# A change to a kernel

A Trainium2 kernel in raw Bass. Each change is traced through the code before it is run; then its result is given, and at the end why.

## The inputs

From the reference program:

~~~python
kernel_name = 'mk_gnn_resnorm_d4_gnn_r32_95d23c'
~~~

The reference program's inputs, by name, type and shape:

~~~text
x: float32 [3125, 128]
src: int32 [100000]
dst: int32 [100000]
L0_gnn_W1: float32 [128, 256]
L0_gnn_b1: float32 [128]
L0_gnn_g1: float32 [128]
L0_gnn_be1: float32 [128]
L0_gnn_W2: float32 [128, 128]
L0_gnn_b2: float32 [128]
L0_gnn_g2: float32 [128]
L0_gnn_be2: float32 [128]
L1_gnn_W_fwd: float32 [128, 128]
L1_gnn_b_fwd: float32 [128]
L1_gnn_W_bwd: float32 [128, 128]
L1_gnn_b_bwd: float32 [128]
L2_gnn_Wi: float32 [128, 128]
L2_gnn_bi: float32 [128]
L2_gnn_A: float32 [128, 128]
L2_gnn_Wp: float32 [128, 130]
L3_gnn_Wq: float32 [128, 128]
L3_gnn_bq: float32 [128]
L3_gnn_Wk: float32 [128, 128]
L3_gnn_bk: float32 [128]
L3_gnn_Wv: float32 [128, 128]
L3_gnn_bv: float32 [128]
L3_gnn_Wo: float32 [128, 128]
L3_gnn_bo: float32 [128]
~~~

## The kernel

This version passes the check below. Parts that the changes do not touch are left out, as marked.

~~~python
import concourse.bass as bass
from concourse import mybir
from contextlib import ExitStack
P = 128
N = 3125
NB = -(-N // P)
NP = NB * P
E = 100000
GE = 512
NG = -(-E // GE)
EP = NG * GE
NT = EP // P
UE = 2 * GE
NU = EP // UE
PE_EDGES = 256
NPAIR = EP // PE_EDGES
# ... lines 17 to 24 left out
CW = 400
NC = NP // CW
BANK = 512
CHUNKS = [(c, min(BANK, NP - c)) for c in range(0, NP, BANK)]
H = 8
HD = P // H
QUADS = 2
HQ = H // QUADS
HW = 32
QK_SLOTS = ((0, 0), (0, 1), (1, 0), (1, 1), (0, 2), (2, 0))
KQK = len(QK_SLOTS) * HD
# ... lines 36 to 40 left out
EXP_BITS = 0x7F800000
EXP_ONE = 1 << 23
PAIR0 = 512
# ... lines 44 to 50 stand in the diff
    ALU = mybir.AluOpType
    ACT = mybir.ActivationFunctionType
    AX = mybir.AxisListType
    ds = bass.ds
    a_table = nc.dram_tensor("a_table", (NP, 2 * P), f16).ap()
    a_edges = nc.dram_tensor("a_edges", (NG, P, 2 * GE), f16).ap()
    r1_edges = nc.dram_tensor("r1_edges", (P, EP), f32).ap()
    c_parts = nc.dram_tensor("c_parts", (2 * NP, NP), bf16).ap()
    dst_half = nc.dram_tensor("dst_half", (WP, EP // WP), f16).ap()
# ... lines 60 to 67 left out
    dst_flat = dst_half.rearrange("(o a) e -> o (a e)", o=1)
# ... lines 69 to 72 left out
    with ctx:
        def sem(name):
            return ctx.enter_context(nc.semaphore(name))
        at = [-(-nc.sbuf_base // 64) * 64]
        size = {f32: 4, i32: 4, bf16: 2, f16: 2}
        def sb(name, shape, dt):
            n = size[dt]
            for s in shape[1:]:
                n *= s
            t = nc.alloc_sbuf_tensor_at(name, shape, dt, offset=at[0])
            at[0] += -(-n // 64) * 64
            assert at[0] <= nc.sbuf_usable_end, (name, at[0])
            return t
# ... lines 86 to 89 left out
        W = {n: sb(n, [P, a.shape[1]], f32) for n, a in ins.items() if n[0] == "W"}
        V = {n: sb(n, [P, 1], f32) for n, a in ins.items() if n[0] == "v"}
        identf = sb("identf", [P, P], f32)
        identb = sb("identb", [P, P], bf16)
        meanf = sb("meanf", [P, P], f32)
# ... lines 95 to 98 left out
        iota = sb("iota", [P, NP], f16)
# ... lines 100 to 102 left out
        nodec = sb("nodec", [P, NB], f32)
# ... lines 104 to 112 left out
        dst_c = sb("dst_c", [P, NT], f32)
        unit_tab = sb("unit_tab", [1, 4, NU], i32)
        block_tab = sb("block_tab", [1, 4, NWIN], i32)
        parts_tab = sb("parts_tab", [1, 8], i32)
        vec = sb("vec", [P, 32], f32)
        col_b = sb("col_b", [P, 4], bf16)
        col_f = sb("col_f", [P, 8], f32)
        row3 = sb("row3", [3, GE], bf16)
# ... lines 121 to 134 stand in the diff
        def below_top():
            assert at[0] <= top, at[0]
        at[0] = top
# ... lines 138 to 140 left out
        at[0] = base
# ... lines 142 to 156 left out
        at[0] = after_gather
# ... lines 158 to 167 left out
        at[0] = after_gather
        hT = sb("hT", [P, NP], f32)
        after_h = at[0]
        c_ring = sb("c_ring", [P, RING, NP], bf16)
        after_ring = at[0]
        below_top()
        at[0] = after_h
        a_in = sb("a_in", [P, 2, UE // P, 2, P], f16)
        at[0] = after_h
        r1_in = sb("r1_in", [P, 2, UE], f32)
        stats = sb("stats", [P, NG, 6], f32)
        w2s = sb("w2s", [P, P], f32)
        w2t = sb("w2t", [P, P], f32)
        shared = at[0]
        r1 = sb("r1", [P, 2, UE], f32)
# ... lines 183 to 194 stand in the diff
        hp = sb("hp", [P, 2, NP], f16)
        at[0] = after_ring
        hn = sb("hn", [P, NP], f32)
        nd = sb("nd", [P, NB, 3], f32)
        below_top()
        at[0] = base
        selh = sb("selh", [H, P], f32)
        bv_bc = sb("bv_bc", [P, P], f32)
        qp = sb("qp", [P, HQ, NP], bf16)
        kp = sb("kp", [P, HQ, NP], bf16)
# ... lines 205 to 208 left out
        at[0] = attn
# ... lines 210 to 217 left out
        at[0] = attn
# ... lines 219 to 222 left out
        at[0] = z_at
        pw = sb("pw", [P, 4, 2 * CW], f32)
        psum = ctx.enter_context(nc.psum_tensor("psum", [P, 8 * BANK], f32))
        def bank(j, n=BANK):
            return psum[:, j * BANK:j * BANK + n]
        done = {e: sem(f"{e}_stages") for e in ("sp", "pool", "act", "dve", "pe")}
        loaded = sem("loaded")
        step = {e: sem(f"{e}_steps") for e in ("act", "dve", "pe", "pool")}
        held = {e: sem(f"{e}_held") for e in ("act", "dve", "pe", "pool", "sp")}
        steps = dict.fromkeys(step, 0)
        passed = dict.fromkeys(done, 0)
# ... lines 234 to 240 stand in the diff
                 "qk_scaled m_rows_psum ex_ready pw_free o_stored o_ready pv_taken sc_psum h_parts "
                 "one_ready deg_psum deg_taken visit_free visit_ready w2_ready agg_ready agg_sum weff_ready "
                 "hT_next s_free s_psum m_parts_ready attn_ready attn_psum wo_psum out_psum").split()
        S = {n: sem(n) for n in names}
        gathered = [sem(f"gathered{s}") for s in range(4)]
        a_staged = [sem(f"a_staged{s}") for s in range(4)]
        gat_free = [sem(f"gat_free{s}") for s in range(4)]
        a_loaded = [sem(f"a_loaded{s}") for s in range(2)]
        dst_loaded = [sem(f"dst_loaded{s}") for s in range(2)]
        dst_used = [sem(f"dst_used{s}") for s in range(2)]
        r1_stored = [sem(f"r1_stored{s}") for s in range(2)]
        r1_loaded = [sem(f"r1_loaded{s}") for s in range(2)]
        h2_psum = {n: sem(f"h2_psum{n}") for n in (3, 4)}
        h2_taken = {n: sem(f"h2_taken{n}") for n in (3, 4)}
        packed = sem("packed")
        mask_loaded = [sem(f"mask_loaded{r}") for r in range(RING)]
        c_stored = [sem(f"c_stored{r}") for r in range(ROWS)]
        full_loaded = [sem(f"full_loaded{r}") for r in range(3)]
        c_loaded = [sem(f"c_loaded{s}") for s in range(RING)]
        S["c_used"] = sem("c_used")
        def after(eng, s, n):
            if not (isinstance(n, int) and n <= 0):
                eng.wait_ge(s, n)
        def hold(name, eng, s, n):
            eng.wait_ge(s, n)
            eng.sem_inc(held[name], 1)
        def unit(eng, g):
            word = eng.value_load(unit_tab[0:1, 3, ds(g, 1)], min_val=0, max_val=(VISIT0 + NB * NU) * 1024)
            def number(value, least, most):
                return nc.s_assert_within(eng.snap(value), least, most)
            return (number(word & 31, 0, NB - 1), number((word >> 5) & 31, 1, NB),
                    number(word >> 10, 0, VISIT0 + NB * NU))
# ... lines 273 to 292 left out
        def root_act(act, to, of, bias):
            n = roots["act"] = roots["act"] + 1
            act.wait_ge(S["root_asked"], n)
            nc.scalar.activation(to, of, ACT.Sqrt, bias=bias).then_inc(S["root_made"], 1)
# ... lines 297 to 324 left out
        def norm_dve(dve):
# ... lines 326 to 328 left out
            nc.vector.tensor_tensor(y[:, :], y[:, :], psum[:, 0:NP], ALU.subtract).then_inc(S["ln_dve"], 1)
# ... lines 330 to 335 left out
        def _(sp):
            sp.dma_start(x[:, 0:N], ins["xT"]).then_inc(loaded, 16)
            for name in list(W) + list(V):
                sp.dma_start((W if name in W else V)[name][:, :], ins[name]).then_inc(loaded, 16)
# ... lines 340 to 348 left out
            for a in range(2):
                sp.dma_start(pair_bc[:, a, :],
                             pairs_flat[a:a + 1, :].broadcast_to([NWIN, NPAIR])).then_inc(S["rows_back"], 16)
# ... lines 352 to 389 left out
            def fetch_r1(i):
                for s in range(2):
                    after(sp, h2_psum[4], 2 * i + s - 1)
                    sp.dma_start(r1_in[:, s, :], r1_edges[:, ds((2 * i + s) * UE, UE)]).then_inc(r1_loaded[s], 16)
# ... lines 394 to 407 left out
            sp.dma_start(bv_bc[:, :], ins["v_bv"].rearrange("p o -> o p").broadcast_to([P, P])).then_inc(S["bv_back"], 16)
# ... lines 409 to 414 left out
            for quad in range(QUADS):
# ... lines 416 to 422 left out
                for hh in range(HQ):
                    sp.dma_start(kp[KQK:KQK + 3, hh, :], m_rows[3 * hh:3 * hh + 3, :]).then_inc(S["m_rows_stored"], 16)
# ... lines 425 to 442 left out
            for b in range(NB):
                rows = min(P, N - b * P)
                sp.wait_ge(S["out_sb"], b + 1)
                sp.dma_start(out[b * P:b * P + rows, :], y[0:rows, b * P:(b + 1) * P]).then_inc(S["out_stored"], 16)
            sp.wait_ge(S["out_stored"], 16 * NB)
        @block.gpsimd
        def _(pool):
# ... lines 450 to 476 left out
            g.iota(iota[:, :], pattern=[[1, NP]], base=-CENTER, channel_multiplier=0,
                   allow_small_or_imprecise_dtypes=True).then_inc(S["consts_ready"], 1)
# ... lines 479 to 482 left out
            def gather(i):
                for s in range(4):
                    after(pool, gat_free[s], i)
                    after(pool, gathered[(s + 2) % 4], 64 * i + (64 if s >= 2 else 0))
                    g.tensor_copy(gidx[:, s, :], src_i[:, ds(16 * i + 4 * s, 4)]).then_inc(S["row_sb"], 1)
# ... lines 488 to 496 left out
            for n in range(4, 7):
                stage_start("pool", pool)
                if n == 4:
                    pool.wait_ge(S["bn2_ready"], 1)
                    pool.sem_inc(S["agg_added"], VISIT0)
                    def add_sums(i):
                        for s in range(2):
                            first, end, before = unit(pool, 2 * i + s)
                            with pool.Fori(first, end) as b:
                                hold("pool", pool, S["agg_taken"], before + b + 1)
                                hold("pool", pool, S["agg_added"], before + b)
                                g.tensor_tensor(y[:, ds(b * P, P)], y[:, ds(b * P, P)], visit_sum[:, :], ALU.add
                                                ).then_inc(S["agg_added"], 1)
# ... lines 510 to 514 left out
            stepped("pool", pool, g.affine_select(out=selh[:, :], in_=selh[:, :], compare_op=ALU.is_ge, fill=0.0,
                                                  base=0, pattern=[[1, P]], channel_multiplier=-HD))
            stepped("pool", pool, g.affine_select(out=selh[:, :], in_=selh[:, :], compare_op=ALU.is_ge, fill=0.0,
                                                  base=HD - 1, pattern=[[-1, P]], channel_multiplier=HD))
            stepped("pool", pool, g.memset(qp[KQK:P, :, :], 1.0))
            stepped("pool", pool, g.memset(vaug[:, :, :, :], 0.0))
            g.memset(vaug[:, :, :, HD:HD + 1], 1.0).then_inc(S["vaug_ready"], 1)
            stage_end("pool", pool, None)
            for quad in range(QUADS):
                stage_start("pool", pool)
                with pool.Fori(0, NB // RING) as i:
                    for r in range(RING):
                        hold("pool", pool, mask_loaded[r], 16 * i + 16 + quad * (16 * NB // RING))
                        g.tensor_scalar(mask[:, r, :], mask[:, r, :], 0.0, MASKED, ALU.is_equal,
                                        ALU.mult).then_inc(S["mask_ready"], 1)
# ... lines 530 to 536 left out
        def _(act):
# ... lines 538 to 540 left out
            a.activation(squares[:, :], W["W1"][:, :], ACT.Square, accum_out=ab_norms[:, 1:2]
                         ).then_inc(S["squares_ready"], 1)
            act.wait_ge(S["squares_psum"], 1)
            a.activation(ab_norms[:, :], bank(5, 2), ACT.Sqrt, scale=float(P)).then_inc(S["norms_ready"], 1)
            act.wait_ge(S["prep_ready"], 3)
            for b in range(NB):
                act.wait_ge(S["ab_ready"], b + 1)
                o = (b % 4) * BANK
                a.activation(a_parts[:, b, 0, :], psum[:, o:o + P], ACT.Copy, scale=ab_up[:, 0:1].bitcast(f32))
                a.activation(b_parts[:, 0, b * P:(b + 1) * P], psum[:, o + P:o + 2 * P], ACT.Copy,
                             scale=ab_up[:, 0:1].bitcast(f32)).then_inc(S["ab_high"], 1)
            act.wait_ge(S["ab_high"], NB)
# ... lines 553 to 565 stand in the diff
            def evict(i, q):
                w = 4 * i + q
                before = act.value_load(block_tab[0:1, 2, ds(w, 1)], min_val=PAIR0 - NPAIR, max_val=PAIR0 + NWIN * NPAIR)
                end = act.value_load(block_tab[0:1, 1, ds(w, 1)], min_val=1, max_val=NPAIR)
                act.wait_ge(S["slot_free"], before + end + PAIRS)
# ... lines 571 to 625 left out
            root_act(act, q2[:, :], q2[:, :], 0.0)
            root_act(act, dd[:, :], dd[:, :], 0.0)
            with act.Fori(2, steps_act) as i:
                load_rows(i)
            stage_end("act", act, None)
            stage_start("act", act)
            def fetch(i, s):
                after(act, S["h1_psum"], 2 * i + (s - 1))
                for n in (2 * s, 2 * s + 1):
                    act.wait_ge(a_staged[n], 16 * i + 16)
                act.dma_start(a_in[:, s, :, :, :].rearrange("p (o k) m f -> p o (k m f)", o=2),
                              a_edges[ds(4 * i + 2 * s, 2)].rearrange("o p e -> p o e")).then_inc(a_loaded[s], 16)
                after(act, dst_used[s], i)
                act.dma_start(dst_bc[:, s, :], dst_flat[:, ds((2 * i + s) * UE, UE)].broadcast_to([P, UE])
                              ).then_inc(dst_loaded[s], 16)
            for s in range(2):
                fetch(0, s)
            root_act(act, vec[:, 3:4], vec[:, 3:4], eps1[:, 0:1])
            act.wait_ge(S["bn1_ready"], 1)
            def relu1(i, s):
                after(act, h2_psum[3], 2 * i + s - 1)
                after(act, r1_stored[s], 16 * i)
                act.wait_ge(S["h1_psum"], 2 * i + s + 1)
                a.activation(r1[:, s, :], psum[:, s * UE:(s + 1) * UE], ACT.Relu, scale=vec[:, 4:5],
                             bias=vec[:, 5:6]).then_inc(S["r1_made"], 1)
            def keep_r1(i, s):
                hold("act", act, S["r1_made"], 2 * i + s + 1)
                act.dma_start(r1_edges[:, ds((2 * i + s) * UE, UE)], r1[:, s, :]).then_inc(r1_stored[s], 16)
            def unit_act(i, more):
                for s in range(2):
                    relu1(i, s)
                    if more:
                        fetch(i + 1, s)
                    keep_r1(i, s)
            unit_act(0, True)
            with act.Fori(1, NU // 2 - 1) as i:
                unit_act(i, True)
            unit_act(NU // 2 - 1, False)
            for s in range(2):
                act.wait_ge(r1_stored[s], 16 * (NU // 2))
            stage_end("act", act, None)
            stage_start("act", act)
            root_act(act, vec[:, 3:4], vec[:, 3:4], eps1[:, 0:1])
            act.wait_ge(S["w2_psum"], 1)
            a.activation(w2s[:, :], bank(6, P), ACT.Copy)
            for k in range(GE // P):
                last = a.activation(row3[:, k * P:(k + 1) * P], bank(7)[0:3, 0:P], ACT.Copy)
            last.then_inc(S["bn2_ready"], 1)
# ... lines 674 to 686 stand in the diff
            relu2(0, 1)
            take_sums(0, 0)
            with act.Fori(1, NU // 2) as i:
# ... lines 690 to 696 left out
            def messages(q, width, scales):
                for b in range(NB):
                    act.wait_ge(S["node_psum"], q * NB + b + 1)
                    for m, (to, factor) in enumerate(scales):
                        o = (b % 4) * BANK + m * P
                        last = a.activation(to[:, b * P:(b + 1) * P], psum[:, o:o + P], ACT.Copy,
                                            scale=nd[:, b, factor:factor + 1])
# ... lines 704 to 711 left out
            a.activation(y[:, :], y[:, :], ACT.Relu, bias=vec[:, 8:9]).then_inc(S["gcn_relu"], 1)
# ... lines 713 to 716 left out
            a.activation(hT[:, :], psum[:, 0:NP], ACT.Relu, bias=V["v_bi"][:, 0:1]).then_inc(S["hT_ready"], 1)
            for k in range(GNN_LAYERS):
                messages(1 + k, P, ((hn, 2),))
                act.wait_ge(S["asym_psum"], k + 1)
                a.activation(y[:, :], psum[:, 0:NP], ACT.Relu).then_inc(S["asym_taken"], 1)
# ... lines 722 to 732 left out
            a.activation(z[:, :], psum[:, 0:NP], ACT.Identity, bias=V["v_bk"][:, 0:1]).then_inc(S["qk_scaled"], 1)
            stage_end("act", act, None)
            for quad in range(QUADS):
# ... lines 736 to 748 left out
                def sums_out(j):
                    act.wait_ge(S["pw_free"], j * pairs + (2 + quad * NC) * pairs)
                    after(act, S["o_stored"], 16 * (j + quad * NC))
                    a.activation(o_sb[:, :], bank(6, CW), ACT.Copy).then_inc(S["o_ready"], 1)
                    hold("act", act, S["o_ready"], j + 1 + quad * NC)
                    act.sem_inc(S["pv_taken"], 1)
                    act.dma_start(head_sums[quad, :, ds(j * CW, CW)], o_sb[:, :]).then_inc(S["o_stored"], 16)
# ... lines 756 to 775 left out
        def _(dve):
            v = nc.vector
            def do(i):
                stepped("dve", dve, i)
# ... lines 780 to 792 left out
            def split_messages(whole, taken):
                for i in range(NB // RING):
                    if taken is not None:
                        dve.wait_ge(S["node_taken"], taken + (i + 1) * RING)
                    at = slice(i * RING * P, (i + 1) * RING * P)
# ... lines 798 to 825 left out
            dve.wait_ge(S["norms_ready"], 1)
# ... lines 827 to 842 left out
            dve.wait_ge(S["consts_ready"], 1)
# ... lines 844 to 875 left out
            do(v.tensor_scalar(wtmp[:, 1, :], identf[:, :], vec[:, 9:10], None, ALU.mult))
            do(v.tensor_tensor(weff[:, :], weff[:, :], wtmp[:, 1, :], ALU.add))
            dve.sem_inc(S["weff_ready"], 1)
            dve.wait_ge(S["norms_ready"], 2)
            do(v.tensor_scalar(bound[:, 0:1], norms4[:, 3:4], NORM, None, ALU.mult))
# ... lines 881 to 887 stand in the diff
            do(v.tensor_scalar(scale_down[:, :], expo[:, :], float(-14 * EXP_ONE), None, ALU.add))
            do(v.tensor_scalar(W["Wfb"][:, :], W["Wfb"][:, :], scale_up[:, 0:1].bitcast(f32), None, ALU.mult))
            do(v.tensor_scalar(weff[:, :], weff[:, :], scale_up[:, 1:2].bitcast(f32), None, ALU.mult))
# ... lines 891 to 904 left out
            def window(eng, w):
                first = eng.value_load(block_tab[0:1, 0, ds(w, 1)], min_val=0, max_val=NPAIR - 2)
                end = eng.value_load(block_tab[0:1, 1, ds(w, 1)], min_val=2, max_val=NPAIR)
                before = eng.value_load(block_tab[0:1, 2, ds(w, 1)], min_val=PAIR0 - NPAIR, max_val=PAIR0 + NWIN * NPAIR)
                return first, end, before
            def low_counts(w, q):
                dve.wait_ge(S["evicted"], w + 1)
                v.tensor_tensor(c_lo[:, q, :], c_sum[:, q, :], c_hi[:, q, :], ALU.subtract).then_inc(S["lo_made"], 1)
            def count_four(i):
                for q in range(4):
                    w = 4 * i + q
                    first, end, before = window(dve, w)
# ... lines 917 to 984 left out
            def count(g, k, s, last=GE):
                dve.wait_ge(h2_psum[3], k + 1)
                for half, n in ((0, GE), (1, last)):
                    i = v.bn_stats(stats[:, ds(2 * g + half, 1), :].rearrange("p o s -> p (o s)"),
                                   bank(4 + 2 * s + half, n))
                i.then_inc(h2_taken[3], 1)
            def pass1(i):
                for s in range(2):
                    g = 2 * i + s
                    first, end, before = unit(dve, g)
                    hold("dve", dve, dst_loaded[s], 16 * i + 16)
                    with dve.Fori(first, end) as b:
                        dve.wait_ge(S["visit_free"], before + b + 1)
                        v.tensor_scalar(oht[:, ds((before + b) & 1, 1), :].rearrange("p o e -> p (o e)"),
                                        dst_bc[:, s, :], nodec[:, ds(b, 1)], None,
                                        ALU.is_equal).then_inc(S["visit_ready"], 1)
                    after(dve, dst_used[s], i)
                    v.memset(vec[:, 30 + s:31 + s], 0.0).then_inc(dst_used[s], 1)
                    if not isinstance(i, int):
                        count(2 * i + (s - 2), 2 * i + s - 2, s)
            dve.sem_inc(S["visit_ready"], VISIT0)
            pass1(0)
            with dve.Fori(1, NU // 2) as i:
                pass1(i)
            count(NU - 2, NU - 2, 0)
            count(NU - 1, NU - 1, 1, LAST)
            stage_end("dve", dve, None)
            stage_start("dve", dve)
# ... lines 1013 to 1052 stand in the diff
            split_messages(hn, 0)
            dve.wait_ge(S["agg_sum"], 1)
            do(v.scalar_tensor_tensor(y[:, :], psum[:, 0:NP], scale_down[:, 0:1].bitcast(f32), dd[:, :],
# ... lines 1056 to 1091 left out
            dve.wait_ge(S["vaug_ready"], 1)
# ... lines 1093 to 1099 left out
            for quad in range(QUADS):
# ... lines 1101 to 1105 left out
                with dve.Fori(0, NB // RING) as i:
                    for r in range(RING):
                        hold("dve", dve, S["mask_ready"], i * RING + r + 1 + quad * NB)
                        for n in range(halves):
# ... lines 1110 to 1112 left out
                            v.tensor_tensor_reduce(
# ... lines 1114 to 1116 left out
                                scale=1.0, scalar=-3e38, op0=ALU.add, op1=ALU.max,
# ... lines 1118 to 1163 left out
            for b in range(NB):
                dve.wait_ge(S["out_psum"], b + 1)
                v.tensor_copy(y[:, b * P:(b + 1) * P], bank(b % 4, P)).then_inc(S["out_sb"], 1)
        @block.tensor
        def _(pe):
            t = nc.tensor
            pe.wait_ge(loaded, 16 * len(ins))
            pe.wait_ge(S["squares_ready"], 1)
            t.matmul(bank(5, 2), meanf[:, :], ab_norms[:, :], start=True, stop=True).then_inc(S["squares_psum"], 1)
            for b in range(NB):
                after(pe, S["ab_taken"], b - 3)
                o = (b % 4) * BANK
# ... lines 1176 to 1183 stand in the diff
            for half in range(2):
                t.matmul(bank(6 + half, HALF)[0:4, :], zerosb[:, 0:4], zerosb[:, 0:HALF], start=True, stop=True)
            def window_pe(w):
                first = pe.value_load(block_tab[0:1, 0, ds(w, 1)], min_val=0, max_val=NPAIR - 2)
                end = pe.value_load(block_tab[0:1, 1, ds(w, 1)], min_val=2, max_val=NPAIR)
# ... lines 1189 to 1208 left out
            def count_four_pe(i):
                for q in range(4):
                    w = 4 * i + q
                    first, end, before = window_pe(w)
# ... lines 1213 to 1224 left out
            def aggregate(q, parts, messages=None):
                def chunk(i):
                    if messages is not None:
                        pe.wait_ge(S["h_parts"], i + (1 + messages * (2 * NB // RING)))
                    for r in range(RING):
                        pe.wait_ge(c_loaded[r], steps_pe * (16 * q) + (i * 16 + 16))
                        first = r * P if isinstance(i, int) else (i % RING) * (RING * P) + r * P
# ... lines 1232 to 1272 left out
            pe.wait_ge(S["deg_taken"], 2)
            aggregate(0, [b_parts[:, m, :] for m in range(2)])
            pe.drain().then_inc(S["deg_psum"], 1)
            stage_end("pe", pe, None)
            stage_start("pe", pe)
            pe.sem_inc(S["visit_free"], VISIT0 + 2)
            def layer1(i, s):
                first, end, before = unit(pe, 2 * i + s)
                after(pe, S["r1_made"], 2 * i + s - 1)
                pe.wait_ge(a_loaded[s], 16 * i + 16)
                for k in range(UE // P):
                    for m in range(2):
                        t.matmul(psum[:, s * UE + k * P:s * UE + (k + 1) * P], a_in[:, s, k, m, :], identb[:, :],
                                 start=(k % (GE // P) == 0 and m == 0), stop=True, skip_group_check=True)
                with pe.Fori(first, end) as b:
                    pe.wait_ge(S["visit_ready"], before + b + 1)
                    for m in range(2):
                        for half in range(2):
                            last = t.matmul(bank(2 * s + half), b_parts[:, m, ds(b * P, P)],
                                            oht[:, ds((before + b) & 1, 1), half * GE:(half + 1) * GE
                                                ].rearrange("p o e -> p (o e)"),
                                            start=False, stop=True, skip_group_check=True)
                    last.then_inc(S["visit_free"], 1)
                t.matmul(bank(2 * s, 1), zerosb[:, 0:P], zerosb[:, 0:1], start=False, stop=True,
                         skip_group_check=True).then_inc(S["h1_psum"], 1)
            def layer2(i, s):
                pe.wait_ge(S["r1_made"], 2 * i + s + 1)
                after(pe, h2_taken[3], 2 * i + s - 1)
                for half in range(2):
                    last = t.matmul(bank(4 + 2 * s + half), W["W2T"][:, :], r1[:, s, half * GE:(half + 1) * GE],
                                    start=True, stop=True)
                last.then_inc(h2_psum[3], 1)
            layer1(0, 0)
            layer1(0, 1)
            layer2(0, 0)
            with pe.Fori(1, NU // 2) as i:
                layer1(i, 0)
                layer2(i + -1, 1)
                layer1(i, 1)
                layer2(i, 0)
            layer2(NU // 2 - 1, 1)
            stage_end("pe", pe, None)
            stage_start("pe", pe)
            pe.wait_ge(S["w2_ready"], 1)
# ... lines 1317 to 1326 stand in the diff
                    last = t.matmul(psum[:, s * UE + k * P:s * UE + (k + 1) * P], r1_in[:, s, k * P:(k + 1) * P],
                                    w2s[:, :], start=False, stop=True, skip_group_check=True)
# ... lines 1329 to 1343 stand in the diff
            layer2_rows(0, 0)
            layer2_rows(0, 1)
            sum_edges(0, 0)
            with pe.Fori(1, NU // 2) as i:
                layer2_rows(i, 0)
                sum_edges(i + -1, 1)
# ... lines 1350 to 1359 stand in the diff
            for b in range(NB):
                last = t.matmul(bank(7)[:, 3 * b:3 * b + 3], hT[:, b * P:(b + 1) * P], identf[:, 0:3],
                                start=True, stop=True)
            last.then_inc(S["nd_psum"], 1)
            node_rows(0, x, W["Wfb"], 2 * P)
# ... lines 1365 to 1396 left out
            for quad in range(QUADS):
# ... lines 1398 to 1400 left out
                with pe.Fori(0, NB) as b:
                    for n in range(halves):
                        hold("pe", pe, S["s_free"], b * halves + n + 1 + quad * NB * halves)
                        for c in range(4):
                            last = t.matmul(bank((n % 2) * 4 + c, CW), kp[0:KQK, n // 2, ds(b * P, P)],
# ... lines 1406 to 1411 stand in the diff
                                       m_parts[:, b, :, :].rearrange("p h m -> p (h m)"), identf[:, :])
                last.then_inc(S["m_rows_psum"], 1)
# ... lines 1414 to 1454 left out
            for b in range(NB):
                after(pe, S["out_sb"], b - 3)
                t.transpose(bank(b % 4, P), x[:, b * P:(b + 1) * P], identf[:, :]).then_inc(S["out_psum"], 1)
# ... lines 1458 to 1461 left out
def kernel(**inputs):
# ... lines 1463 to 1501 left out
    for name, array in laid.items():
        array = _np.ascontiguousarray(array)
        arrays[f"in_{name}"] = array
        ins[name] = nc.dram_tensor(f"in_{name}", array.shape, _mybir.dt.from_np(array.dtype), kind="ExternalInput").ap()
# ... lines 1506 to 1509 left out
~~~

## The check

Each version is built for the chip and then run in the instruction-level simulator with its race detector on. The run must end, and the outputs must be finite and agree with the reference within bounds. A version can fail by a data race, a semaphore race, a deadlock, NaN or inf, wrong values, a read of memory that it has not written, or a refusal by the build. The simulator fills memory that was never written with NaN and refuses most reads of bytes that still belong to an earlier tile.

## Change 1, to the kernel above

~~~diff
--- before.py
+++ after.py
@@ -44,7 +44,7 @@
 VISIT0 = 64
 RING = 5
 PAIRS = 4
-OHD = 4
+FILL = 6
 ROWS = 4
 def gnn(nc, ins, out):
     f32, bf16, f16, i32 = mybir.dt.float32, mybir.dt.bfloat16, mybir.dt.float16, mybir.dt.int32
@@ -121,14 +121,14 @@
         weff = sb("weff", [P, P], f32)
         wtmp = sb("wtmp", [P, 4, P], f32)
         squares = sb("squares", [P, 2 * P], f32)
-        norms4 = sb("norms4", [P, 6], f32)
+        norms4 = sb("norms4", [P, 4], f32)
         ab_norms = sb("ab_norms", [P, 2], f32)
         ab_up = sb("ab_up", [P, 1], i32)
         ab_down = sb("ab_down", [P, 1], i32)
-        bound = sb("bound", [P, 3], f32)
-        expo = sb("expo", [P, 3], i32)
-        scale_up = sb("scale_up", [P, 3], i32)
-        scale_down = sb("scale_down", [P, 3], i32)
+        bound = sb("bound", [P, 2], f32)
+        expo = sb("expo", [P, 2], i32)
+        scale_up = sb("scale_up", [P, 2], i32)
+        scale_down = sb("scale_down", [P, 2], i32)
         degs = sb("degs", [4, SUB], f32)
         base = at[0]
         top = nc.sbuf_usable_end // 64 * 64 - 3 * NP * 4
@@ -183,12 +183,9 @@
         dst_bc = sb("dst_bc", [P, 2, UE], f16)
         oht = sb("oht", [P, 2, UE], bf16)
         below_top()
-        at[0] = base
-        u = sb("u", [P, 2, UE // P, 2, P], f16)
-        ohd = sb("ohd", [P, OHD, UE // P, P], f16)
-        dst_h = sb("dst_h", [P, NT], f16)
-        assert at[0] <= after_h
         at[0] = shared
+        u = sb("u", [P, 2, UE], f32)
+        ohd = sb("ohd", [P, 2, UE], f32)
         visit_sum = sb("visit_sum", [P, P], f32)
         below_top()
         at[0] = base
@@ -234,7 +231,7 @@
         names = ("root_asked root_made ln_dve ln_psum ln_sq prep_ready rows_back "
                  "windows_back ab_high ab_taken a_stored over1_ready over_back h1_psum bv_back "
                  "qk_parts_ready qk_stored mask_used m_rows_ready m_rows_stored sums_back out_sb "
-                 "out_stored consts_ready row_sb r1_made bn2_ready agg_added agg_taken low_ready sums_ready sums_turned vaug_ready mask_ready "
+                 "out_stored consts_ready row_sb r1_made bn2_ready agg_added agg_taken vaug_ready mask_ready "
                  "pw_ready ab_ready slot_free evicted lo_made deg_used degs_taken  over_ready halves_psum halves_taken "
                  "bn1_ready w2_psum agg_done agg_psum node_psum node_taken nd_psum nd_sb gcn_sum gcn_relu "
                  "weff_abs squares_ready squares_psum norms_ready asym_ready hT_psum hT_ready asym_psum asym_taken delta_ready tanh_ready bq_ready qk_psum "
@@ -553,13 +550,12 @@
             act.wait_ge(S["weff_ready"], 1)
             a.activation(wtmp[:, 0, :], weff[:, :], ACT.Abs, accum_out=vec[:, 9:10]).then_inc(S["weff_abs"], 1)
             act.wait_ge(S["weff_ready"], 2)
-            for k, (of, n) in enumerate(((weff, P), (W["WiT"], P), (V["v_bi"], 1), (W["Wfb"], 2 * P),
-                                             (V["v_g2"], 1), (V["v_be2"], 1))):
+            for k, (of, n) in enumerate(((weff, P), (W["WiT"], P), (V["v_bi"], 1), (W["Wfb"], 2 * P))):
                 after(act, S["squares_ready"], k and k + 1)
                 a.activation(squares[:, 0:n], of[:, 0:n], ACT.Square, accum_out=norms4[:, k:k + 1]
                              ).then_inc(S["squares_ready"], 1)
             act.wait_ge(S["squares_psum"], 2)
-            a.activation(norms4[:, :], bank(5, 6), ACT.Sqrt, scale=float(P)).then_inc(S["norms_ready"], 1)
+            a.activation(norms4[:, :], bank(5, 4), ACT.Sqrt, scale=float(P)).then_inc(S["norms_ready"], 1)
             act.wait_ge(S["norms_ready"], 2)
             stage_end("act", act, None)
             stage_start("act", act)
@@ -674,13 +670,12 @@
             def relu2(i, s):
                 after(act, S["agg_done"], 2 * i + s - 1)
                 act.wait_ge(h2_psum[4], 2 * i + s + 1)
-                a.activation(u[:, s, :, 0, :], psum[:, s * UE:(s + 1) * UE].rearrange("p (k f) -> p k f", f=P), ACT.Relu
-                             ).then_inc(h2_taken[4], 1)
+                a.activation(u[:, s, :], psum[:, s * UE:(s + 1) * UE], ACT.Relu).then_inc(h2_taken[4], 1)
             def take_sums(i, s):
                 first, end, before = unit(act, 2 * i + s)
                 with act.Fori(first, end) as b:
                     act.wait_ge(S["agg_added"], before + b)
-                    act.wait_ge(S["agg_psum"], before + b + OHD)
+                    act.wait_ge(S["agg_psum"], before + b + 2)
                     a.activation(visit_sum[:, :], bank(4, P), ACT.Copy).then_inc(S["agg_taken"], 1)
             act.sem_inc(S["agg_taken"], VISIT0)
             relu2(0, 0)
@@ -881,7 +876,6 @@
             do(v.scalar_tensor_tensor(bound[:, 1:2], norms4[:, 1:2], NORM, norms4[:, 2:3], ALU.mult, ALU.add))
             do(v.tensor_scalar(bound[:, 1:2], bound[:, 1:2], float(GNN_LAYERS), NORM, ALU.add, ALU.mult))
             do(v.tensor_tensor(bound[:, 1:2], bound[:, 1:2], norms4[:, 0:1], ALU.mult))
-            do(v.scalar_tensor_tensor(bound[:, 2:3], norms4[:, 4:5], E ** 0.5, norms4[:, 5:6], ALU.mult, ALU.add))
             do(v.tensor_scalar(bound[:, :], bound[:, :], 2.0 ** -60, 2.0 ** 60, ALU.max, ALU.min))
             do(v.tensor_single_scalar(expo[:, :], bound[:, :].bitcast(i32), EXP_BITS, op=ALU.bitwise_and))
             do(v.tensor_scalar(scale_up[:, :], expo[:, :], -1.0, float(268 * EXP_ONE), ALU.mult, ALU.add))
@@ -1013,40 +1007,28 @@
             dve.wait_ge(h2_taken[3], NU)
             do(v.bn_aggr(vec[:, 2:4], stats[:, :, :].rearrange("p g s -> p (g s)")))
             batch_norm(V["v_g2"][:, 0:1], V["v_be2"][:, 0:1], V["v_b2"][:, 0:1], 6)
-            do(v.tensor_copy(dst_h[:, :], dst_c[:, :]))
-            do(v.tensor_scalar(vec[:, 6:8], vec[:, 6:8], scale_up[:, 2:3].bitcast(f32), None, ALU.mult))
             do(v.tensor_scalar(w2t[:, :], W["W2"][:, :], vec[:, 6:7], None, ALU.mult))
             split_col(vec[:, 7:8])
             do(v.memset(y[:, :], 0.0))
             dve.sem_inc(S["w2_ready"], 1)
             dve.sem_inc(S["agg_ready"], VISIT0)
-            def low_part(i, s):
-                dve.wait_ge(h2_taken[4], 2 * i + s + 1)
-                v.scalar_tensor_tensor(u[:, s, :, 1, :], psum[:, s * UE:(s + 1) * UE].rearrange("p (k f) -> p k f", f=P),
-                                       0.0, u[:, s, :, 0, :], ALU.max, ALU.subtract).then_inc(S["low_ready"], 1)
-            def one_hot_rows(i, s):
-                g = 2 * i + s
-                first, end, before = unit(dve, g)
-                low_part(i, s)
-                with dve.Fori(first, end) as b:
-                    dve.wait_ge(S["agg_psum"], before + b)
-                    v.tensor_tensor(ohd[:, ds((before + b) & (OHD - 1), 1), :, :].rearrange("p o k d -> p (o k) d"),
-                                    iota[:, ds(b * P, P)].rearrange("p (o d) -> p o d", o=1).broadcast_to([P, UE // P, P]),
-                                    dst_h[:, ds(g * (UE // P), UE // P)].rearrange("p (k o) -> p k o", o=1
-                                                                                   ).broadcast_to([P, UE // P, P]),
-                                    ALU.is_equal).then_inc(S["agg_ready"], 1)
             def pass2(i):
                 for s in range(2):
-                    one_hot_rows(i, s)
+                    g = 2 * i + s
+                    first, end, before = unit(dve, g)
+                    with dve.Fori(first, end) as b:
+                        dve.wait_ge(S["agg_psum"], before + b)
+                        for k in range(UE // P):
+                            last = v.tensor_scalar(ohd[:, ds((before + b) & 1, 1), k * P:(k + 1) * P
+                                                       ].rearrange("p o e -> p (o e)"), iota[:, ds(b * P, P)],
+                                                   dst_c[:, ds(g * (UE // P) + k, 1)], None, ALU.is_equal)
+                        last.then_inc(S["agg_ready"], 1)
             pass2(0)
             with dve.Fori(1, NU // 2) as i:
                 pass2(i)
             first, end, before = unit(dve, NU - 1)
             dve.wait_ge(S["agg_added"], before + end)
-            dve.sem_inc(S["sums_ready"], 1)
-            dve.wait_ge(S["sums_turned"], 1)
-            do(v.scalar_tensor_tensor(y[:, :], psum[:, 0:NP], scale_down[:, 2:3].bitcast(f32), x[:, :],
-                                      ALU.mult, ALU.add))
+            do(v.tensor_tensor(y[:, :], y[:, :], x[:, :], ALU.add))
             norm_dve(dve)
             stage_start("dve", dve)
             do(v.tensor_tensor(vec[:, 8:9], V["v_bf"][:, 0:1], V["v_bb"][:, 0:1], ALU.add))
@@ -1176,8 +1158,8 @@
                 t.matmul(psum[:, o:o + 2 * P], z[:, b * P:(b + 1) * P], W["W1"][:, :],
                          start=True, stop=True).then_inc(S["ab_ready"], 1)
             pe.wait_ge(S["consts_ready"], 1)
-            pe.wait_ge(S["squares_ready"], 7)
-            t.matmul(bank(5, 6), meanf[:, :], norms4[:, :], start=True, stop=True).then_inc(S["squares_psum"], 1)
+            pe.wait_ge(S["squares_ready"], 5)
+            t.matmul(bank(5, 4), meanf[:, :], norms4[:, :], start=True, stop=True).then_inc(S["squares_psum"], 1)
             stage_end("pe", pe, None)
             stage_start("pe", pe)
             pe.sem_inc(S["slot_free"], PAIR0 + PAIRS)
@@ -1317,10 +1299,10 @@
             t.transpose(bank(6, P), w2t[:, :], identf[:, :])
             t.transpose(bank(7)[0:3, 0:P], col_f[:, 0:3], identf[:, :]).then_inc(S["w2_psum"], 1)
             pe.wait_ge(S["bn2_ready"], 1)
-            pe.sem_inc(S["agg_psum"], VISIT0 + OHD - 1)
+            pe.sem_inc(S["agg_psum"], VISIT0 + 1)
             def layer2_rows(i, s):
                 pe.wait_ge(r1_loaded[s], 16 * i + 16)
-                after(pe, S["low_ready"], 2 * i + s - 1)
+                after(pe, h2_taken[4], 2 * i + s - 1)
                 for half in range(2):
                     t.matmul(bank(2 * s + half), onesb[0:3, 0:P], row3[:, :], start=True, stop=True)
                 for k in range(UE // P):
@@ -1329,15 +1311,15 @@
                 last.then_inc(h2_psum[4], 1)
             def sum_edges(i, s):
                 first, end, before = unit(pe, 2 * i + s)
-                hold("pe", pe, S["low_ready"], 2 * i + s + 1)
+                hold("pe", pe, h2_taken[4], 2 * i + s + 1)
                 with pe.Fori(first, end) as b:
                     pe.wait_ge(S["agg_taken"], before + b)
                     pe.wait_ge(S["agg_ready"], before + b + 1)
                     for k in range(UE // P):
-                        for m in range(2):
-                            last = t.matmul(bank(4, P), ohd[:, ds((before + b) & (OHD - 1), 1), k, :].rearrange("p o d -> p (o d)"),
-                                            u[:, s, k, m, :], start=(k == 0 and m == 0),
-                                            stop=(k == UE // P - 1 and m == 1))
+                        last = t.matmul(bank(4, P), u[:, s, k * P:(k + 1) * P],
+                                        ohd[:, ds((before + b) & 1, 1), k * P:(k + 1) * P
+                                            ].rearrange("p o e -> p (o e)"),
+                                        start=(k == 0), stop=(k == UE // P - 1))
                     last.then_inc(S["agg_psum"], 1)
                 t.matmul(bank(6, 1), zerosb[:, 0:P], zerosb[:, 0:1], start=True, stop=True
                          ).then_inc(S["agg_done"], 1)
@@ -1350,10 +1332,6 @@
                 layer2_rows(i, 1)
                 sum_edges(i, 0)
             sum_edges(NU // 2 - 1, 1)
-            pe.wait_ge(S["sums_ready"], 1)
-            for b in range(NB):
-                last = t.matmul(psum[:, b * P:(b + 1) * P], y[:, b * P:(b + 1) * P], identf[:, :], start=True, stop=True)
-            last.then_inc(S["sums_turned"], 1)
             norm_pe(pe)
             stage_end("pe", pe, None)
             stage_start("pe", pe)
@@ -1406,6 +1384,10 @@
                                             qp[0:KQK, n // 2, ((n % 2) * 4 + c) * CW:((n % 2) * 4 + c + 1) * CW],
                                             start=True, stop=True)
                         last.then_inc(S["s_psum"], 1)
+                        for c in range(FILL):
+                            t.matmul(psum[:, ((n % 2) * 4 + c % 4) * BANK + CW:((n % 2) * 4 + c % 4 + 1) * BANK],
+                                     kp[0:KQK, n // 2, ds(b * P, P)], qp[0:KQK, n // 2, 0:BANK - CW],
+                                     start=True, stop=True)
                 pe.wait_ge(S["m_parts_ready"], quad + 1)
                 for b in range(NB):
                     last = t.transpose(psum[0:HQ * 3, b * P:(b + 1) * P],
~~~

### Trace

1. Hunks in order.
 - Constants: `OHD = 4` goes, `FILL = 6` arrives.
 - `norms4` is 4 wide instead of 6; `bound`, `expo`, `scale_up`, `scale_down` are 2 wide.
 - `u` and `ohd` become f32 `[P, 2, UE]` at `shared`; `dst_h` goes and `visit_sum` moves behind `ohd`.
 - Semaphores `low_ready`, `sums_ready`, `sums_turned` go.
 - ACT: four squares; Sqrt from `bank(5, 4)`; `relu2` writes f32 `u`; `take_sums` waits `before + b + 2`.
 - DVE: the third bound, `dst_h` copy, scaling and `low_part` go; eight `tensor_scalar` per visit fill `ohd`; the end is a plain `y + x`.
 - PE: `squares_ready` 5; `agg_psum` starts at VISIT0 + 1; `layer2_rows` and `sum_edges` wait on `h2_taken[4]`; operands are swapped; the turning matmuls go.
 - PE attention: six extra matmuls per `n`, into columns 400 to 511 of the score banks.

2. Norms. `squares_ready` is 1 from W1, then k = 0..3 give 2, 3, 4, 5. For k = 1 ACT waits 2, for k = 3 it waits 4. PE waits 5, multiplies all four `norms4` columns, each written by an `accum_out`. Output is `bank(5, 4)`, read four wide. `bound[:, 1:2]` and the other printed reads use columns 0 to 3 of `norms4`. The removed columns' printed users (`scale_up[:, 2:3]`, `scale_down[:, 2:3]`) are removed too. Counts agree.

3. Space. From `after_h`: `r1_in` 8192, `stats` 196·24 = 4704 padded to 4736, `w2s` 512, `w2t` 512, so `shared` = `after_h` + 13952. Then `u` 8192, `ohd` 8192, `visit_sum` 512: end at `after_h` + 30848. The passing `c_ring` takes 5·3200·2 = 32000 from the same `after_h` and is followed by `below_top()`. It fits.

4. Does `u` overlay something live? `u` covers `r1`; `ohd` covers `dst_bc` (4096) and `oht` (4096). These belong to the preceding stage. ACT waits `r1_stored[s]` at 16·49 before its `stage_end`, PE and DVE also call `stage_end`, and the next users follow `stage_start`, whose body is left out. The first `u` write also waits `h2_psum[4]`, from PE work after its own stage start. The old layout placed `visit_sum` over `r1` across the same boundary. No new lifetime conflict appears in the printed lines.

5. One-hot ring. First visit has `before + b` = 64. PE sets `agg_psum` to 65. DVE visits 0 and 1 need 64 and 65, both met; visit 2 needs 66, reached after PE finishes visit 0, which read slot 0. Slot is `& 1`, so two slots match. ACT visit 0 needs 66, the first real completion; visit 1 needs 67. PE visit 0 needs `agg_taken` 64 and `agg_ready` 65; visit 1 needs `agg_taken` 65, after ACT copied bank 4. The increment on the eighth DVE instruction covers the earlier seven on that FIFO queue. The ring holds for first, middle and last visits.

6. `u` ring and banks 0 to 3. Unit 0: PE fills banks 0 and 1, increments `h2_psum[4]` to 1; ACT writes `u[0]`, increments `h2_taken[4]` to 1; `sum_edges` waits 1. Unit 2: `layer2_rows` waits `h2_taken[4]` ≥ 1, so ACT's read is done; `relu2` waits `agg_done` ≥ 1, so PE's reads of `u[0]` are done. Last unit 97: `sum_edges(48, 1)` waits 98. The removed `low_ready` guarded a DVE read of the banks and a DVE write of the second half of `u`, both gone with `low_part`, so the weaker wait suffices.

7. Meaning. Stationary `u` is [edge, feature], moving `ohd` is [edge, node]: output [feature, node], summed over 8 chunks into `bank(4, P)`, one bank, `start` on k = 0 only. POOL adds it to `y[:, b*P...]`, feature-major, which is the layout of `x`. Formerly [node, feature] needed the turning matmul; now it does not. Removing both scalings is consistent. `iota` was compared with a copy of `dst_c`, so the centred values agree; a f32 `[P, 1]` scalar against f16 data is legal on VectorE by the Trainium skill's "VectorE: DVE Perf Modes" page. Index g·8 + k reaches 783 of NT = 784.

8. End of the stage. DVE waits `agg_added` ≥ `before + end`, so all POOL additions, and hence all ACT copies of bank 4, are complete before `y + x`. The PE now goes straight to `norm_pe`, whose body is left out; its printed counterpart signals `ln_dve` on its subtract of the `psum` result. Nothing printed shows a missing wait.

9. Fill matmuls, shapes. For n = 0, c = 0..5 write banks 0, 1, 2, 3, 0, 1 at columns 400 to 511; for n = 1 banks 4 to 7, ending at column 4096. The moving operand is 112 wide, as is the output. Operands are the same bf16 tensors the score matmuls read. Values are never wanted, and score columns 0 to 399 are not written.

10. Is anything ordering the fill against the score reader? PE order for b = 0, n = 0: wait `s_free`, four score matmuls into banks 0 to 3, the last with `.then_inc(S["s_psum"], 1)`, then the six fills with no wait. The consumer is the DVE loop with `v.tensor_tensor_reduce(`, ops ADD and max, for `n in range(halves)`; its wait and source lines are left out. Yet `s_psum` is what announces scores, and PE reuses banks only after `s_free`. Once the fourth score matmul completes, DVE may read banks 0 to 3 while fills write those very banks.

11. Could the `s_free` hold close this? It stands before the score matmuls of n, and admits them because the previous readers of that bank group ended. The readers of the present scores begin after it. Disjoint columns do not help: the Trainium skill's "PSUM — Partial Sum Buffer" page says a TensorE write and a VectorE read in one bank and quadrant collide even at disjoint columns, returning wrong data. Fills use 128 output partitions, so all quadrants are involved. It recurs for every n, b and both quads.

12. Other effects of the fills. The transposes after `m_parts_ready` come later on the same PE queue, and matmuls complete in program order. `start=True` clears bits only, and no accumulation is open in those banks. No `s_psum` increment is added, so counts hold and no deadlock arises.

13. Weighing. The rewritten edge sum holds in space, counts and layout. The fault found is the unguarded PE write to score banks already handed over by `s_psum`. The uncertain point is whether disjoint columns in one bank are reported, as the reader's lines are unseen; the check names PSUM bank conflicts among data races. The forecast is a data race in the first attention quad.

Verdict before the run: it fails with a data race (chance of passing: 27 in 100).

### Result

The version failed with a data race.

~~~text
PsumBankConflict: PSUM bank conflict (core 0): DVE READ(psum) and the earlier PE WRITE(psum) both use PSUM bank 0, partitions 0-31, and nothing orders them: the earlier instruction is PE instruction #9881 and engine DVE is only synchronized with PE instructions through #9876.
Prior Instruction I-13071 :  PE Matmult out=[dt.float32@psum_set+400:[[4096, 128], [1, 112]]] in=[dt.bfloat16@qp_165_set:[[12800, 96], [1, 112]], dt.bfloat16@kp_166_set:R[PE_tmp_13061][[12800, 96], [1, 128]]] start_tensor_calc=True stop_tensor_calc=True tile_size=(128, 128) tile_position=(0, 0) 
Current Instruction I-7012 : DVE TENSOR_TENSOR_REDUCE_ADD_MAX out=[dt.bfloat16@masked_171_set:[[3200, 128], [1, 1600]], dt.float32@mx_172_set:[[8, 128], [1, 1]]] in=[dt.float32@psum_set:[[4096, 128], [512, 4], [1, 400]], dt.bfloat16@mask_170_set:[[16000, 128], [1, 1600]], -300000000000000000000000000000000000000, 1] isa_opcode=174 verify=True op_name=TENSOR_TENSOR_REDUCE_ADD_MAX rd1_en=True subdim=0 shape=CustomDveShape.TTSS imm2=0.0 row=1 perf_max=0 stateful=False 
~~~

## Trying a fix

Step 10 found it: PE write #9881, 112 columns at `psum_set+400`, is a fill in bank 0, behind the `s_psum` increment; DVE's reduce is ordered only through #9876. The increment is moved behind the fills; both bank groups carry scores, so neither is spare for them.

~~~diff
--- before.py
+++ after.py
@@ -1384,9 +1384,9 @@
                                             qp[0:KQK, n // 2, ((n % 2) * 4 + c) * CW:((n % 2) * 4 + c + 1) * CW],
                                             start=True, stop=True)
+                        for c in range(FILL):
+                            last = t.matmul(psum[:, ((n % 2) * 4 + c % 4) * BANK + CW:((n % 2) * 4 + c % 4 + 1) * BANK],
+                                            kp[0:KQK, n // 2, ds(b * P, P)], qp[0:KQK, n // 2, 0:BANK - CW],
+                                            start=True, stop=True)
                         last.then_inc(S["s_psum"], 1)
-                        for c in range(FILL):
-                            t.matmul(psum[:, ((n % 2) * 4 + c % 4) * BANK + CW:((n % 2) * 4 + c % 4 + 1) * BANK],
-                                     kp[0:KQK, n // 2, ds(b * P, P)], qp[0:KQK, n // 2, 0:BANK - CW],
-                                     start=True, stop=True)
                 pe.wait_ge(S["m_parts_ready"], quad + 1)
                 for b in range(NB):
~~~

Matmuls complete in order, so the increment on the sixth fill covers the four scores and all fills; the `s_free` hold already admits writes to that bank group. One increment per `n` remains, so counts and deadlock freedom stay. Columns 0 to 399 keep their values, and no space is added. The remaining risk is a wrong value or a later fault that this stop hid, in the rewritten edge sum or in left-out lines; it looks small. Chance of passing: 88 in 100.

The patched version passed the check.

The run confirms, in the simulator and not on a chip, that an increment on the sixth fill orders all six before the DVE read, and that the edge sum as a whole agrees with the reference; no hunk was tested alone. The patch cures the fault and keeps `FILL`. It gives up the overlap of the fills with the reading of their own scores. Placing the loop between the `s_free` hold and the score matmuls would also put them before the increment; that form was not run.

## Why change 1 failed

The rule is on the PSUM page of the Trainium skill: a TensorE write and a VectorE read that overlap in time in one bank and quadrant collide even at disjoint columns. Before the change, PE in its loop over `b` wrote nothing to a bank group between its `s_psum` increment and the next `s_free` grant. A run on a chip can go wrong: the page reports `PSUM_COLLISION` and wrong data for colliding reads when the accesses overlap.

The trace in hindsight. The forecast was right. Steps 10 and 11 decided it. One clause of step 13 is false: the printed check lists a data race but does not name PSUM bank conflicts; only the result shows that one is reported as a data race. The space sum of 30848 against 32000, the semaphore values 64 to 67 and the last index 783 of 784 all recount.

Step 10 inferred the reader's source and wait from `v.tensor_tensor_reduce(`, whose lines are left out; the message confirms the PSUM read and the missing order. Step 13's doubt about disjoint columns is settled: the checker reports them. Step 11 and the fix leaned on unseen `s_free` increments, and steps 4 and 8 on unseen stage and norm code. The patched version keeps the rewritten norms and edge sum, so its pass bears out the conclusions of steps 2 to 8 for the version as a whole, though not each reason given for them.

To carry over. When an access is added after the instruction whose increment hands a PSUM bank to another engine, check what orders it against that engine's accesses by bank and quadrant, even where its columns are disjoint and its result unused.
